# A change to a kernel

A Trainium2 kernel in raw Bass. Each change is traced through the code before it is run; then its result is given, and at the end why.

## The inputs

From the reference program:

~~~python
kernel_name = 'mk_gnn_preln_d4_gnn_r16_9c8155'
~~~

The reference program's inputs, by name, type and shape:

~~~text
x: float32 [3125, 64]
src: int32 [100000]
dst: int32 [100000]
edge_attr_64: float32 [100000, 64]
L0_gnn_W: float32 [8, 64, 64]
L0_gnn_a: float32 [8, 128, 1]
L0_gnn_merge_kernel: float32 [512, 64]
L1_gnn_w1_l: float32 [64, 64]
L1_gnn_b1: float32 [64]
L1_gnn_w1_r: float32 [64, 64]
L1_gnn_w2_l: float32 [64, 64]
L1_gnn_b2: float32 [64]
L1_gnn_w2_r: float32 [64, 64]
L2_gnn_W: float32 [64, 128]
L2_gnn_b: float32 [64]
L3_gnn_W_att: float32 [64, 512]
L3_gnn_att_src: float32 [8, 64]
L3_gnn_att_dst: float32 [8, 64]
L3_gnn_bias_att: float32 [64]
L3_gnn_W1: float32 [64, 128]
L3_gnn_b1: float32 [128]
L3_gnn_W2: float32 [128, 64]
L3_gnn_b2: float32 [64]
L3_gnn_ln1_g: float32 [64]
L3_gnn_ln1_b: float32 [64]
L3_gnn_ln2_g: float32 [64]
L3_gnn_ln2_b: float32 [64]
~~~

## The kernel

This version passes the check below. Parts that the changes do not touch are left out, as marked.

~~~python
import math
from contextlib import ExitStack
import concourse.bass as bass
from concourse import mybir
from concourse.bass import OrderedEngineSet
F32 = mybir.dt.float32
BF16 = mybir.dt.bfloat16
F16 = mybir.dt.float16
I32 = mybir.dt.int32
ALU = mybir.AluOpType
ACT = mybir.ActivationFunctionType
AX = mybir.AxisListType
N, E, F, H = 3125, 100000, 64, 8
P = 125
W = N // P
# ... lines 16 to 31 stand in the diff
EARLY = 2
# ... lines 33 to 39 stand in the diff
TB = (TILES + TILE - 1) // TILE
RING = 12
PACK = 16
FIELD = 8
BLK = 128
J = 16
NW = W * BLK // J
STEPS3 = TILES + NW - 1
KJ = -(-STEPS3 // PACK) * PACK
STEPS = 4
BLOCKS = [(0, 7), (7, 6), (13, 6), (19, 6)]
WIDEST = 7
PAIR = 2
IN_BANK = 4
# ... lines 54 to 56 left out
PART = 64
NP = -(-TILES // PART)
# ... lines 59 to 65 left out
        self.eng, self.sem, self.n = eng, sem, 0
# ... lines 67 to 70 left out
def rounds(nc, eng, step, load, steps, u):
    last = steps // u - 1
    def one_round(q):
        if load:
            values = load(q)
            for j in range(u):
                step(q, j, values[j])
        else:
            for j in range(u):
                step(q, j)
    one_round(0)
    with nc.Fori(1, last, 1, engines=OrderedEngineSet([eng.engine]), hint_back_edge=True) as q:
        one_round(q)
    one_round(last)
def early(q, j, n):
    return isinstance(q, int) and q == 0 and j < n
def over(ap, shape):
    return ap.to_broadcast(list(shape))
class SharedSems:
    def __init__(self, nc, stack, n):
        self.nc, self.used = nc, 0
        self.all = [stack.enter_context(nc.semaphore(f"shared{i}")) for i in range(n)]
        assert [x.num for x in self.all] == list(range(self.all[0].num, self.all[0].num + n))
    def reset(self):
        if self.used:
            first = self.all[0].num
            self.nc.all_engine_barrier(sems_to_clear=range(first, first + self.used))
        self.used = 0
# ... lines 99 to 101 left out
class Scope:
# ... lines 103 to 106 left out
    def sb(self, name, shape, dt=F32):
        return self.stack.enter_context(self.nc.sbuf_tensor(f"{self.tag}_{name}", shape, dt))
    def ps(self, name, shape=(128, 512)):
        return self.stack.enter_context(self.nc.psum_tensor(f"{self.tag}_{name}", list(shape), F32))
    def sem(self, name):
        return self.shared.take()
    def sems(self, name, n):
        return [self.sem(f"{name}{i}") for i in range(n)]
    def pool_dma_sems(self, name, n):
        return [self.stack.enter_context(self.nc.semaphore(f"{self.tag}_{name}{i}")) for i in range(n)]
# ... lines 117 to 121 left out
        last = v.memset(weights[:, i:i + 1], float(2 ** (FIELD + i - 1) if i else 1))
# ... lines 123 to 126 left out
class Unpack:
    def __init__(self, nc, engine, kind, words, count):
        self.nc, self.engine, self.kind, self.words, self.count, self.last = nc, engine, kind, words, count, -1
    def window(self, k):
        assert k == self.last + 1
        self.last = k
        if k % PACK == 0:
            _, values = self.nc.values_load_multi_w_load_instructions(
                self.words[0:1, k // PACK:k // PACK + 1], engines=[self.kind], min_val=0, max_val=2 ** (FIELD + PACK - 1) - 1,
                skip_runtime_bounds_check_because="pack_windows makes words of FIELD + PACK - 1 bits")
# ... lines 137 to 142 left out
    def place(self, k, window, ring):
        low, high = max(0, k - self.count + 1) // ring, min(k, TILES - 1) // ring
        if low == high:
            place = window * -1 + (k - low * ring)
        else:
            past = self.engine.snap(window * -1 + (k - high * ring))
            place = past + (past < 0) * ring
        return self.engine.snap(place).with_bounds(min_val=0, max_val=ring - 1)
# ... lines 151 to 154 left out
def layer_norm(nc, own, s, x, y, relu=True):
# ... lines 156 to 169 left out
    own(v.tensor_tensor(y, s.cen[:, :, :], over(s.var[:, :].unsqueeze(2), (P, W, F)), ALU.mult))
    if relu:
        own(v.tensor_scalar(y, y, 0.0, None, ALU.max))
def norm_root(nc, act, s, n):
    act.wait_ge(s.var_ready, n)
    nc.scalar.activation(s.root[:, :], s.var[:, :], ACT.Sqrt).then_inc(s.root_ready, 1)
def set_up(nc, m, io):
    with ExitStack() as stack:
        s = Scope(nc, stack, "setup", m.shared)
# ... lines 179 to 211 stand in the diff
            own(g.memset(m.ones[:, :], 1.0))
            own(g.affine_select(out=m.upto[:, :], in_=m.ones[:, :], compare_op=ALU.is_ge, fill=0.0,
# ... lines 214 to 220 stand in the diff
            nc.vector.tensor_copy(m.node_iota[:, :], ints[:, :])
            nc.vector.tensor_copy(m.step_iota[:, :], step_ints[:, 0:KV])
            nc.vector.tensor_copy(m.tile_iota[:, :], step_ints[:, :])
            nc.vector.tensor_copy(m.node_row[:, :], step_ints[:, 0:P])
            nc.vector.tensor_copy(m.window_iota[:, :], step_ints[:, 0:J])
            nc.vector.tensor_copy(m.code_iota[:, :].rearrange("p (b d) -> p b d", d=D),
                                  step_ints[0:P, 0:CW].rearrange("p (d b) -> p b d", d=D))
            nc.vector.tensor_copy(m.group_iota[:, :], group_ints[:, :])
# ... lines 229 to 261 stand in the diff
            own(v.scalar_tensor_tensor(mask[:, :], win[:, :], -float(P), key[:, :], ALU.mult, ALU.add))
# ... lines 263 to 276 stand in the diff
                own(v.memset(spare[:, j:KV:DEEP], float(V + j)))
            own(v.tensor_tensor(spare[:, :], spare[:, :], t.window_f[0:1, :], ALU.subtract))
# ... lines 279 to 296 stand in the diff
        tables = Tables(nc, s, m)
        count = Count(nc, s, m)
        block = stack.enter_context(nc.Block())
        tables.write(block, count)
class Count:
# ... lines 302 to 316 stand in the diff
    def uses(q, j):
# ... lines 318 to 355 stand in the diff
        def add(q, j):
            k, b = UV * q + j, j % 2
            dve.wait_ge(self.count_ready, k + 1)
            if early(q, j, 1):
                v.tensor_copy(self.sum[0][:, :, :], self.ps[0][0:P, :, 0:CW // 2]).then_inc(self.sum_ready, 1)
                return
            dve.wait_ge(self.sum_ready, k)
            if not early(q, j, DEEP):
                dve.wait_ge(self.sum_out[j % DEEP], 16 * self.uses(q, j))
            v.scalar_tensor_tensor(self.sum[j % DEEP][:, :, :], self.sum[(j - 1) % DEEP][:, :, :],
                                   m.fine.same[0:P, bass.ds(k, 1)], self.ps[b][0:P, :, 0:CW // 2],
# ... lines 367 to 378 stand in the diff
        rounds(nc, dve, step, None, KV, UV)
        add(KV // UV - 1, UV - 1)
    def act(self, act):
# ... lines 382 to 391 stand in the diff
            act.wait_ge(self.off_ready, k + 1)
            nc.scalar.activation(self.src_hot[b][:, :, :], self.off[b][:, :, :], ACT.Relu, scale=-1.0,
                                 bias=m.ones[0:P, 0:1]).then_inc(self.src_hot_ready, 1)
        rounds(nc, act, step, None, KV, UV)
    def pe(self, pe):
        nc = self.nc
        def step(q, j):
            k, b = UV * q + j, j % 2
            pe.wait_ge(self.src_hot_ready, k + 1)
            pe.wait_ge(self.hot_ready, k + 1)
            if not early(q, j, 2):
                pe.wait_ge(self.sum_ready, k - 1)
            for t in range(T):
                for c in range(2):
                    last = nc.tensor.matmul(self.ps[b][0:P, c, 0:CW // 2], self.src_hot[b][:, t, :],
                                            self.pair_hot[b][:, t, c * (CW // 2):(c + 1) * (CW // 2)],
                                            start=(t == 0), stop=(t == T - 1))
            last.then_inc(self.count_ready, 1)
        rounds(nc, pe, step, None, KV, UV)
class Tables:
    def __init__(self, nc, s, m):
        self.nc, self.s, self.m = nc, s, m
        norm_scratch(s)
        used = DEEP * CW
# ... lines 416 to 425 left out
    def write(self, block, count):
        nc, m, s = self.nc, self.m, self.s
        @block.vector
        def _(dve):
            own = Own(dve, self.own_sem)
            v = nc.vector
            layer_norm(nc, own, s, m.x[:, :, :], m.h[:, :, :])
            v.memset(s.mean[:, 0:1], 0.0).then_inc(self.h_ready, 1)
            dve.wait_ge(self.vec_ready, 1)
            v.tensor_copy(self.vec[:, :], self.ps_v[0:F, 0:2 * H]).then_inc(self.vec_copied, 1)
            dve.wait_ge(self.scores_ready, 1)
            far = self.ps_s[0:P, 0:W * H].rearrange("p (w h) -> p w h", h=H)
            own(v.tensor_scalar(m.far_past[:, :, :], far, -0.8, None, ALU.mult))
            own(v.tensor_scalar(m.far_left[:, :, :], far, -1.0, 2.0, ALU.mult, ALU.add))
            count.dve(dve)
# ... lines 441 to 470 left out
        def _(act):
            norm_root(nc, act, s, 1)
            for c in range(self.chunks):
                act.wait_ge(self.turned, c + 1)
                n = P * (min(4 * c + 4, W) - 4 * c)
                nc.scalar.activation(self.h_turned[:, 4 * c * P:4 * c * P + n], self.ps_t[c % 2][0:F, 0:n],
                                     ACT.Copy).then_inc(self.copied, 1)
            for c in range(self.chunks):
                act.wait_ge(self.rows_ready, c + 1)
                n = P * (min(4 * c + 4, W) - 4 * c)
                for a, scale in enumerate((1.0, 0.2)):
                    nc.scalar.activation(self.score_rows[:, a, 4 * c * P:4 * c * P + n], self.ps_t[c % 2][0:H, 0:n],
                                         ACT.Copy, scale=scale).then_inc(self.rows_copied, 1)
            count.act(act)
        @block.sync
        def _(sp):
            sp.wait_ge(self.rows_copied, 2 * self.chunks)
            sp.dma_start(m.score_rows.rearrange("a h n -> h a n"), self.score_rows).then_inc(self.written, 16)
            count.sp(sp)
            sp.wait_ge(self.written, 16)
def attend(nc, m, tag):
    blocks = [(p, w0, n) for p in range(0, H, PAIR) for w0, n in BLOCKS]
    steps = [(b, w) for b in range(len(blocks)) for w in range(W)]
    with ExitStack() as stack:
        s = Scope(nc, stack, tag, m.shared)
        size, used = WIDEST * P, 0
        z, near, raw, laid = [], [], [], []
        for group, n, columns in ((z, ZS, PAIR * size), (near, 2, 2 * PAIR * size), (raw, RAWS, size), (laid, 2, size)):
# ... lines 499 to 509 left out
        near_in, raw_in = s.sems("near_in", 2), s.sems("raw_in", RAWS)
        h_ready, laid_out, added, bent, raised = (s.sem(n) for n in ("h_ready", "laid_out", "added", "bent", "raised"))
        count_ready, weighed, summed, evicted = (s.sem(n) for n in ("count_ready", "weighed", "summed", "evicted"))
        blank, value_ready, value_copied = s.sem("blank"), s.sem("value_ready"), s.sem("value_copied")
        heads_ready, inv_ready, shared, gathered, kept = (
            s.sem(n) for n in ("heads_ready", "inv_ready", "shared", "gathered", "kept"))
        block = stack.enter_context(nc.Block())
# ... lines 517 to 547 left out
        def _(pool):
            g = nc.gpsimd
            g.memset(value[:, :, :], 0.0).then_inc(blank, 1)
            pool.wait_ge(blank, 1)
            g.memset(value[F:F + 1, :, F:F + 1], 1.0).then_inc(blank, 1)
            pool.wait_ge(blank, 2)
# ... lines 554 to 563 left out
            for k, (b, w) in enumerate(steps):
# ... lines 565 to 568 left out
                g.tensor_copy(laid[k % 2][:, 0:n * P].rearrange("p (b v d) -> p b v d", b=n, d=D),
                              raw[k % RAWS][:, 0:n * P].rearrange("p (v b d) -> p b v d", b=n, d=D)).then_inc(laid_out, 1)
# ... lines 571 to 574 left out
        def _(dve):
# ... lines 576 to 588 left out
            def weigh(k):
# ... lines 590 to 592 left out
                for c in range(2):
                    lo, hi = per * c * P, min(per * (c + 1), n) * P
# ... lines 595 to 622 left out
        def _(act):
# ... lines 624 to 634 left out
            def evict(b):
# ... lines 636 to 639 left out
                whole, rest = n // IN_BANK, n % IN_BANK
# ... lines 641 to 646 left out
            act.wait_ge(blank, 2)
            nc.scalar.activation(value[0:F, :, 0:F], head_ps[0:F, 0, :].rearrange("p (h f) -> p h f", h=H), ACT.Copy).then_inc(value_copied, 1)
# ... lines 649 to 657 left out
        def _(pe):
# ... lines 659 to 671 left out
            def add_up(k):
# ... lines 673 to 677 left out
                for c in range(-(-n // IN_BANK)):
                    lo, hi = c * IN_BANK * P, min((c + 1) * IN_BANK, n) * P
# ... lines 680 to 704 left out
class Counts:
    def __init__(self, nc, stack, m):
# ... lines 707 to 710 left out
        self.first, self.per = [0, n], n
        self.loads = [x for x in range(2 * n) if not n <= x < n + HELD]
# ... lines 713 to 717 left out
        arena = m.arena[0:P, :].rearrange("p (i v c) -> p i v c", i=HELD, c=CW)
        self.sb = [arena[:, i, :, :] for i in range(HELD)]
# ... lines 720 to 722 left out
    def load(self, sp, x):
        w, n = self.chunks[self.order[x]]
        b = self.buffer[x]
        for lo, hi in ((0, WIDE), (WIDE, P)):
# ... lines 727 to 729 left out
def count_sum(nc, m, tag, turn_no, with_tiles=False):
# ... lines 731 to 733 left out
    with ExitStack() as stack:
# ... lines 735 to 737 left out
        ps = [s.ps(f"ps{i}") for i in range(2)]
        turned_ps = [s.ps(f"turned_ps{i}") for i in range(2)]
        h_ready, sums_ready, sums_copied, turned, done = (
            s.sem(n) for n in ("h_ready", "sums_ready", "sums_copied", "turned", "done"))
        tiles = Tiles(nc, s, m) if with_tiles else None
        block = stack.enter_context(nc.Block())
        if tiles:
            @block.gpsimd
            def _(pool):
                tiles.gpsimd(pool)
        @block.sync
        def _(sp):
            for c, x in enumerate(order):
                if c == HELD and tiles:
                    tiles.sp(sp)
                if c >= HELD:
                    sp.wait_ge(sums_ready, c - HELD + 1)
                if x in held.loads and x >= EARLY:
                    held.load(sp, x)
        @block.vector
        def _(dve):
            nc.vector.memset(h_one[:, :, F:F + 1], 1.0)
            nc.vector.tensor_copy(h_one[:, :, 0:F], m.h[:, :, :]).then_inc(h_ready, 1)
            for c, (w, n) in enumerate(chunks):
                if c == 2 and tiles:
                    tiles.find_finish(dve)
                if c == 4 and tiles:
                    tiles.select(dve)
                if c == 6 and tiles:
                    tiles.relate(dve)
                dve.wait_ge(turned, c + 1)
                nc.vector.tensor_copy(m.acc[:, w:w + n, 0:F + 1], turned_ps[c % 2][0:P, 0:n * (F + 1)].rearrange(
                    "p (w f) -> p w f", f=F + 1)).then_inc(done, 1)
        @block.scalar
        def _(act):
            for c, (w, n) in enumerate(chunks):
                act.wait_ge(sums_ready, c + 1)
                if c >= 2:
                    act.wait_ge(turned, c - 1)
                nc.scalar.activation(sums[c % 2][:, 0:n * P], ps[c % 2][0:F + 1, 0:n * P], ACT.Copy).then_inc(sums_copied, 1)
        @block.tensor
        def _(pe):
# ... lines 780 to 789 left out
            for c, x in enumerate(order):
                w, n = chunks[c]
                counts = held.sb[held.buffer[x]]
# ... lines 793 to 807 left out
class Tiles:
# ... lines 809 to 811 left out
        self.src_f, self.key = (s.sb(n, [TILE, TB, TILE]) for n in ("src_float", "key_tiles"))
        self.bounds, self.last = s.sb("bounds", [TILE, W - 1]), s.sb("last_of_tile", [TILE, TB])
        self.flags, self.finish = s.sb("flags", [TILE, TB, W - 1]), s.sb("finish", [TILE, TB])
        self.index_i, self.index = s.sb("index_i", [TILE, TB], I32), s.sb("index", [TILE, TB])
        self.done = [s.sb(f"done{b}", [TILE, KT]) for b in range(TB)]
        self.tile_f, self.window_f = s.sb("tile_f", [TILE, KT]), s.sb("window_f", [TILE, KT])
# ... lines 818 to 820 left out
        self.ps = s.ps("tiles_ps", (128, 2, 512))
        self.cleared, self.loaded, self.step = s.sem("tiles_cleared"), s.sem("tiles_loaded"), s.sem("tiles_step")
        self.to_pe, self.from_pe = s.sem("tiles_operands"), s.sem("tiles_sums")
    def used(self, b):
# ... lines 825 to 830 left out
    def sp(self, sp):
        full = TILE * TILE * (TB - 1)
        whole = self.used(TB - 1) - 1
# ... lines 834 to 843 left out
        own = Own(dve, self.step)
        self.own = own
# ... lines 846 to 873 left out
        v, m, own = self.nc.vector, self.m, self.own
# ... lines 875 to 909 left out
        hot_ready, msg_ready, sums_ready, acc_ready, zeroed = (
            s.sem(n) for n in ("hot_ready", "msg_ready", "sums_ready", "acc_ready", "zeroed"))
# ... lines 912 to 914 left out
        block = stack.enter_context(nc.Block())
# ... lines 916 to 938 left out
        def _(pool):
            nc.gpsimd.memset(m.acc[:, :, 0:F], 0.0).then_inc(zeroed, 1)
            windows3.gpsimd(pool)
            for b in range(batches):
                if b >= RING:
                    pool.wait_ge(sums_ready, finished(b))
                for t in range(tiles_of(b)):
                    k = U * b + t
                    pool.indirect_dma_start(rows[:, b % RING, t, :], None, m.hidden_rows[:, :],
                                            bass.IndirectOffsetOnAxis(ap=m.tile_src[:, k:k + 1], axis=0)
                                            ).then_inc(rows_in[b % RING], 16)
# ... lines 950 to 1045 left out
        block = stack.enter_context(nc.Block())
        @block.vector
        def _(dve):
            own, v = Own(dve, own_sem), nc.vector
            own(v.scalar_tensor_tensor(m.gathered[:, :, :], m.gathered[:, :, :], 0.2, m.gathered[:, :, :], ALU.mult, ALU.max))
            own(v.tensor_tensor(m.x[:, :, :], m.x[:, :, :], m.gathered[:, :, :], ALU.add))
            layer_norm(nc, own, s, m.x[:, :, :], m.h[:, :, :])
        @block.scalar
        def _(act):
            norm_root(nc, act, s, 1)
        @block.sync
        def _(sp):
            for x in range(EARLY):
                m.held.load(sp, x)
# ... lines 1060 to 1069 left out
        block = stack.enter_context(nc.Block())
# ... lines 1071 to 1093 left out
        def _(pe):
            dense.pe_turn(pe, cat, 2 * F)
            dense.pe_out(pe, 2 * F, weight)
        @block.scalar
        def _(act):
            dense.act(act, 2 * F)
            if kind == "last":
                norm_root(nc, act, s, 1)
        if kind == "last":
            @block.sync
            def _(sp):
                sp.wait_ge(rows_ready, 1)
                sp.dma_start(m.hidden_rows[:, :].rearrange("(w p) c -> p w c", p=P), m.h[:, :, :]).then_inc(written, 16)
                sp.wait_ge(written, 16)
# ... lines 1108 to 1118 left out
        self.dst_i, self.key = s.sb("w3_dst", [TILE, TB, TILE], I32), s.sb("w3_key", [TILE, TB, TILE])
        self.block, self.rest = s.sb("w3_block", [TILE, TB, TILE]), s.sb("w3_rest", [TILE, TB, TILE])
# ... lines 1121 to 1123 left out
        self.bounds, self.last = s.sb("w3_bounds", [TILE, NW - 1]), s.sb("w3_last", [TILE, TB])
        self.flags, self.finish = s.sb("w3_flags", [TILE, TB, NW - 1]), s.sb("w3_finish", [TILE, TB])
        self.done = s.sb("w3_done", [TILE, TB, KJ])
        self.tile_f, self.window_f = s.sb("w3_tile_f", [TILE, KJ]), s.sb("w3_window_f", [TILE, KJ])
# ... lines 1128 to 1133 left out
        self.empty, self.place = s.sb("w3_empty", [P, W]), s.sb("w3_place", [P, W])
        self.last_i = s.sb("w3_last_i", [BLK, W], I32)
        self.blank, self.low, self.zero = s.sb("w3_blank", [TILE, 46, 2 * H]), s.sb("w3_low", [1, H]), s.sb("w3_zero", [BLK - P, R3])
        self.ps, self.small = s.ps("w3_ps", (128, 2, 512)), s.ps("w3_small")
        self.cleared, self.loaded, self.step = s.sem("w3_cleared"), s.sem("w3_loaded"), s.sem("w3_step")
        self.to_pe, self.from_pe, self.blanks = s.sem("w3_operands"), s.sem("w3_sums"), s.sem("w3_blanks")
# ... lines 1140 to 1152 left out
        whole = self.used(TB - 1) - 1
# ... lines 1154 to 1181 left out
        own = Own(dve, self.step)
        self.own = own
# ... lines 1184 to 1223 left out
        v, m, own = self.nc.vector, self.m, self.own
# ... lines 1225 to 1241 left out
        before, inside = self.small[0:P, 64:64 + W], self.small[0:P, 128:128 + W]
# ... lines 1243 to 1287 left out
        block = stack.enter_context(nc.Block())
# ... lines 1289 to 1329 left out
        def _(act):
            norm_root(nc, act, s, 1)
            for c in range(chunks):
                act.wait_ge(turned, c + 1)
                n = P * (min(4 * c + 4, W) - 4 * c)
                nc.scalar.activation(h_turned[:, 4 * c * P:4 * c * P + n], ps_t[c % 2][0:F, 0:n], ACT.Copy).then_inc(copied, 1)
        @block.sync
        def _(sp):
            sp.dma_start(m.x_rows.rearrange("(w p) f -> p w f", p=P), m.x[:, :, :]).then_inc(written, 16)
            sp.wait_ge(rows_ready, 1)
            sp.dma_start(m.table3[0:N, :].rearrange("(w p) c -> p w c", p=P), rows[:, :, :]).then_inc(written, 16)
            sp.wait_ge(values_ready, 1)
            sp.dma_start(m.node_values[:, :].rearrange("(w p) c -> p w c", p=P), m.values3[:, :, :]).then_inc(written, 16)
            sp.dma_start(m.node_loop[:, :].rearrange("(w p) h -> p w h", p=BLK), loop[:, :, :]).then_inc(written, 16)
            sp.wait_ge(written, 64)
def part_tiles(p):
    return min(PART, TILES - PART * p)
def attend3(nc, m):
    groups = -(-STEPS3 // STEPS)
    with ExitStack() as stack:
# ... lines 1350 to 1355 left out
        key, same, gate = s.sb("key", [PART, TILE]), s.sb("same", [PART, TILE + 1]), s.sb("gate", [PART, TILE + 1])
        in_first, in_last = s.sb("in_first", [PART, TILE]), s.sb("in_last", [PART, TILE])
        raw = s.sb("raw", [PART, TILE, 2 * H])
        z, top, spare = s.sb("z", [PART, H, TILE]), s.sb("top", [PART, H, TILE]), s.sb("spare", [TILE, H * TILE])
# ... lines 1360 to 1381 left out
        hot_ready, sums_ready, acc_ready = (s.sem(n) for n in ("hot_ready", "sums_ready", "acc_ready"))
        less_ready, loop_exp, loop_turned, select_ready = (s.sem(n) for n in ("less_ready", "loop_exp", "loop_turned", "select_ready"))
        rows_in, base = m.rows_in, list(m.rows_base)
        block = stack.enter_context(nc.Block())
# ... lines 1386 to 1394 left out
        def _(sp):
            def load_keys(p):
# ... lines 1397 to 1401 left out
                first = PART * TILE * p
                whole = n if p + 1 < NP else n - 1
# ... lines 1404 to 1408 left out
            def load_raw(p):
                n, first = part_tiles(p), PART * TILE * p
# ... lines 1411 to 1416 left out
            for p in range(NP):
                if p + 2 < NP:
                    load_keys(p + 2)
                n, first = part_tiles(p), PART * TILE * p
# ... lines 1421 to 1450 left out
        def _(dve):
            own, v = Own(dve, own_sem), nc.vector
            unpack, windows = Unpack(nc, nc.vector, mybir.EngineType.DVE, m.words3, NW), {}
            def prepare(p):
# ... lines 1455 to 1508 left out
                if p:
                    _, values = nc.values_load_multi_w_load_instructions(
                        m.start_step[0:1, p - 1:p], engines=[mybir.EngineType.DVE], min_val=0, max_val=KJ - 1,
                        skip_runtime_bounds_check_because="a tile's last step is under KJ - 1")
# ... lines 1513 to 1523 left out
                v.tensor_tensor(z[N_, :, :], z[N_, :, :], top[N_, :, :], ALU.subtract).then_inc(z_ready, 1)
            def build(g):
# ... lines 1526 to 1533 left out
                last.then_inc(hot_ready, 1)
# ... lines 1535 to 1549 left out
            v.tensor_copy(select[:, :, :], over(m.ident[0:H, 0:H].unsqueeze(2), (H, H, J))).then_inc(select_ready, 1)
# ... lines 1551 to 1566 left out
        def _(pe):
            def turn_far(p):
# ... lines 1569 to 1571 left out
                n, place = part_tiles(p), PART * p % RING3
# ... lines 1573 to 1597 left out
            def sums(g):
                pe.wait_ge(hot_ready, g + 1)
                if g >= 4:
                    pe.wait_ge(acc_ready, STEPS * (g - 3))
                for k in steps_of(g):
                    i, place = k - STEPS * g, unpack.place(k, unpack.window(k), RING3)
# ... lines 1604 to 1622 left out
        def _(act):
            for p in range(NP):
# ... lines 1625 to 1629 left out
                nc.scalar.activation(top_out[0:n].rearrange("p e h -> p h e"), top[0:n, :, :], ACT.Copy).then_inc(top_copied, 1)
                act.wait_ge(att_turned, p + 1)
                place = PART * p % RING3
                nc.scalar.activation(att[:, place:place + n, :].rearrange("p t h -> p h t"),
                                     att_ps[:, :].rearrange("p (h t) -> p h t", h=H)[:, :, 0:n], ACT.Copy).then_inc(att_ready, 1)
# ... lines 1635 to 1640 left out
def finish_layer3(nc, m, io, out):
    with ExitStack() as stack:
# ... lines 1643 to 1654 left out
        loaded = s.sem("loaded")
# ... lines 1656 to 1663 left out
        block = stack.enter_context(nc.Block())
# ... lines 1665 to 1670 left out
        def _(dve):
# ... lines 1672 to 1676 left out
            v.tensor_copy(spread[:, :, :], over(m.ident[0:J, 0:J].unsqueeze(1), (J, H, J))).then_inc(spread_ready, 1)
            for w in range(W):
                o, shape = w * per, (TILE, per, F)
                here, mine = m.acc[:, o:o + per, 0:F], share[w % 2][:, :, :]
                dve.wait_ge(own_spread, w + 1)
                v.tensor_tensor(mine, ps_r[w % 2][:, :].rearrange("p (i f) -> p i f", f=F),
                                over(m.loop3[:, o:o + per].unsqueeze(2), shape), ALU.mult).then_inc(share_used, 1)
                dve.wait_ge(share_used, w + 1)
                own(v.tensor_tensor(here, here, mine, ALU.add))
                v.tensor_tensor(here, here, over(inv[:, o:o + per].unsqueeze(2), shape), ALU.mult).then_inc(acc_ready, 1)
            dve.wait_ge(loaded, 112)
# ... lines 1688 to 1704 left out
        def _(pe):
# ... lines 1706 to 1726 left out
            pe.wait_ge(loaded, 112)
# ... lines 1728 to 1751 left out
        def _(act):
            for w in range(W):
                if w >= 2:
                    act.wait_ge(heads_out, w - 1)
                for a in range(2):
                    act.wait_ge(turned, 2 * w + a + 1)
                    nc.scalar.activation(turned_sb[w % 2][:, :, a * BLK // 2:(a + 1) * BLK // 2].rearrange("f h (i j) -> f i h j", j=J),
                                         ps_t[a][0:F, :].rearrange("f (i h j) -> f i h j", h=H, j=J),
                                         ACT.Copy).then_inc(copied, 1)
            act.wait_ge(loaded, 112)
            norm_root(nc, act, s, 1)
            dense1.act(act, F)
            for c in range(chunks):
                act.wait_ge(ff_psum, c + 1)
                n = P * (min(4 * c + 4, W) - 4 * c)
                nc.scalar.activation(hidden[:, 4 * c * P:4 * c * P + n], ps_t[c % 2][:, 0:n], ACT.Relu,
                                     bias=ff1_b[:, 0:1]).then_inc(ff_ready, 1)
            norm_root(nc, act, s, 2)
        @block.sync
        def _(sp):
            for w in range(W):
                sp.dma_start(own_rows[:, w * per:(w + 1) * per, :],
                             m.table3[w * P:w * P + BLK, :].rearrange("(i j) c -> j i c", j=J)[:, :, 0:F]).then_inc(own_in, 16)
            sp.dma_start(value[:, :, :], io["value3"]).then_inc(loaded, 16)
            sp.dma_start(h[:, :, :], m.table3[0:N, :].rearrange("(w p) c -> p w c", p=P)[:, :, 0:F]).then_inc(loaded, 16)
            sp.dma_start(x[:, :, :], m.x_rows.rearrange("(w p) f -> p w f", p=P)).then_inc(loaded, 16)
            sp.dma_start(vectors[:, :], io["rows"][3:9, :].rearrange("a n -> (a n)").partition_broadcast(P)).then_inc(loaded, 16)
            sp.dma_start(ff1[:, :], io["ff1"]).then_inc(loaded, 16)
            sp.dma_start(ff1_b[:, :], io["ff1_b"]).then_inc(loaded, 16)
            sp.dma_start(ff2[:, :], io["ff2"]).then_inc(loaded, 16)
            sp.wait_ge(result_ready, 1)
            sp.dma_start(out.rearrange("(w p) f -> p w f", p=P), x1[:, :, :]).then_inc(written, 16)
            sp.wait_ge(written, 16)
class Memory:
    pass
def program(nc, io, out):
    m = Memory()
    with ExitStack() as stack:
        def sb(name, shape, dt=F32):
            return stack.enter_context(nc.sbuf_tensor(name, shape, dt))
        def ints(name, shape):
            return sb(name, shape, I32)
        m.ident, m.ones, m.upto = (sb(n, [128, 128]) for n in ("ident", "ones", "upto"))
# ... lines 1795 to 1797 left out
        m.mask3, m.unmask3 = sb("mask3", [TILE, 2 * TB]), sb("unmask3", [TILE, 2 * TB])
        m.first_edge, m.first_tile = ints("first_edge", [P, W]), ints("first_tile", [PART, NP])
        m.found_index, m.values3 = ints("found_index", [NW // 2, 2, J]), sb("values3", [P, W, 2 * H])
        m.loop3 = sb("loop3", [TILE, NW])
        m.rows_in = [stack.enter_context(nc.semaphore(f"rows_in{i}")) for i in range(RING)]
        m.rows_base = [0] * RING
# ... lines 1804 to 1810 stand in the diff
        m.hidden_rows, m.node_values = dram("hidden_rows", (N, F)), dram("node_values", (N, 2 * H))
        m.node_loop, m.found_rows = dram("node_loop", (W * BLK, H)), dram("found_rows", (W * BLK,), I32)
        m.firsts, m.reference = dram("firsts", (E_PAD + N, 2 * H)), dram("reference", (E_PAD + 1, H))
        m.shared = SharedSems(nc, stack, 48)
        with ExitStack() as first:
            def first_sb(name, shape, dt=F32):
                return first.enter_context(nc.sbuf_tensor(name, shape, dt))
# ... lines 1818 to 1821 left out
            m.tile_iota, m.node_row, m.step_iota = (first_sb(n, [TILE, k]) for n, k in (
                ("tile_iota", KT), ("node_row", P), ("step_iota", KV)))
            m.sums = first_sb("sums", [P, W, F + 1])
            m.tile_rel = first.enter_context(nc.sbuf_tensor("tile_rel", [TILE, KT], F32))
            m.tile_words = first.enter_context(nc.sbuf_tensor("tile_words", [1, KT // PACK], I32))
            with ExitStack() as held:
                m.arena = held.enter_context(nc.sbuf_tensor("arena", [128, HELD * AT_ONCE * V // W * CW], F32))
                m.held = Counts(nc, held, m)
                with ExitStack() as layer0:
# ... lines 1831 to 1849 stand in the diff
                    m.gathered = layer0_sb("gathered", [P, W, F])
                    attend(nc, m, "l0")
                    finish_layer0(nc, m)
                    m.acc = m.sums
                count_sum(nc, m, "l1a", 0, with_tiles=True)
                finish_mean(nc, m, "l1a_end", m.sage1[:, :], m.rows[:, 0:F], "hidden")
                count_sum(nc, m, "l1b", 1)
                finish_mean(nc, m, "l1b_end", m.sage2[:, :], m.rows[:, F:2 * F], "last")
            tile_sum(nc, m, "l2", io["edge_attr"])
            finish_mean(nc, m, "l2_end", m.edge_w[:, :], m.rows[:, 2 * F:3 * F], "edges")
# ... lines 1860 to 1862 left out
        finish_layer3(nc, m, io, out)
def kernel(**inputs):
# ... lines 1865 to 1887 left out
    io = {}
    for name, value in arrays.items():
        arrays[name] = np.ascontiguousarray(value)
        io[name] = nc.dram_tensor(name + "_in", value.shape, mybir.dt.from_np(value.dtype), kind="ExternalInput").ap()
# ... lines 1892 to 1895 left out
~~~

## The check

Each version is built for the chip and then run in the instruction-level simulator with its race detector on. The run must end, and the outputs must be finite and agree with the reference within bounds. A version can fail by a data race, a semaphore race, a deadlock, NaN or inf, wrong values, a read of memory that it has not written, or a refusal by the build. The simulator fills memory that was never written with NaN and refuses most reads of bytes that still belong to an earlier tile.

## Change 1, to the kernel above

~~~diff
--- before.py
+++ after.py
@@ -16,16 +16,15 @@
 T = 4
 U = 8
 G = E // (P * T)
-LANES = 128
+ROWS = 100
+EACH = E // ROWS
+HALVES = EACH // (P * T)
 HF = H * F
 D = 25
 V = N // D
 KV = G + V - 1
 UV = 12
 CW = 26 * D
-C = -(-E // LANES)
-REST = E - (LANES - 1) * C
-PADS = LANES * C - E
 FAR = 1.0e30
 AT_ONCE = 2
 HELD = 4
@@ -33,7 +32,6 @@
 WIDE = 112
 BATCH = 16
 DEEP = 6
-TRAIL = DEEP - 1
 TILE = 128
 TILES = (E + TILE - 1) // TILE
 LAST = E - (TILES - 1) * TILE
@@ -179,33 +177,26 @@
         loaded, made, iota_made = s.sem("loaded"), s.sem("made"), s.sem("iota_made")
         ints = s.sb("ints", [P, P], I32)
         step_ints = s.sb("step_ints", [128, KT], I32)
-        group_ints = s.sb("group_ints", [100, 2], I32)
-        blank = s.sem("blank")
+        group_ints = s.sb("group_ints", [ROWS, HALVES], I32)
         block = stack.enter_context(nc.Block())
         @block.sync
         def _(sp):
             loads = [
                 (m.x[:, :, :], io["x"].rearrange("(w p) f -> p w f", p=P)),
-                (m.last_key[:, :], io["dst"].rearrange("(j p e) -> p j e", p=100, e=P * T)[:, :, P * T - 1]),
+                (m.dst_rows[:, :], io["dst"].rearrange("(r e) -> r e", r=ROWS)),
+                (m.src_rows[:, :], io["src"].rearrange("(r e) -> r e", r=ROWS)),
                 (m.wt0[:, :], io["wt0"]), (m.at0[:, :], io["at0"]), (m.merge[:, :, :], io["merge"]),
                 (m.wt3[:, :], io["wt3"]), (m.at3[:, :], io["at3"]),
                 (m.sage1[:, :], io["sage1"]), (m.sage2[:, :], io["sage2"]), (m.edge_w[:, :], io["edge_w"]),
                 (m.rows[:, :], io["rows"][0:3, :].rearrange("a n -> (a n)").partition_broadcast(P)),
             ]
-            sp.wait_ge(blank, 2)
-            for run, edges in ((m.src_run, io["src"]), (m.dst_run, io["dst"])):
-                for lo, hi in ((0, WIDE), (WIDE, LANES - 1)):
-                    loads.append((run[lo:hi, :], edges[lo * C:hi * C].rearrange("(p c) -> p c", c=C)))
-                loads.append((run[LANES - 1:LANES, 0:REST], edges[E - REST:E].rearrange("(p c) -> p c", p=1)))
             for out, in_ in loads:
-                sp.dma_start(out, in_, allow_slow_non_contiguous=in_.shape[0] == 100).then_inc(loaded, 16)
+                sp.dma_start(out, in_).then_inc(loaded, 16)
             sp.wait_ge(loaded, 16 * len(loads))
         @block.gpsimd
         def _(pool):
             own = Own(pool, made)
             g = nc.gpsimd
-            g.memset(m.src_run[:, :], 0).then_inc(blank, 1)
-            g.memset(m.dst_run[:, :], 0).then_inc(blank, 1)
             own(g.memset(m.ident[:, :], 0.0))
             own(g.affine_select(out=m.ident[:, :], in_=m.ident[:, :], compare_op=ALU.not_equal, fill=1.0,
                                 base=0, pattern=[[-1, 128]], channel_multiplier=1))
@@ -214,7 +205,7 @@
                                 base=0, pattern=[[1, 128]], channel_multiplier=-1))
             own(g.iota(ints[:, :], pattern=[[1, P]], base=0, channel_multiplier=0))
             own(g.iota(step_ints[:, :], pattern=[[1, KT]], base=0, channel_multiplier=0))
-            g.iota(group_ints[:, :], pattern=[[100, 2]], base=0, channel_multiplier=1).then_inc(iota_made, 1)
+            g.iota(group_ints[:, :], pattern=[[1, HALVES]], base=0, channel_multiplier=HALVES).then_inc(iota_made, 1)
         @block.vector
         def _(dve):
             dve.wait_ge(iota_made, 1)
@@ -229,33 +220,36 @@
 def order_edges(nc, m):
     with ExitStack() as stack:
         s = Scope(nc, stack, "order", m.shared)
-        finish, done = s.sb("finish", [100, 2]), s.sb("done", [100, 2, KV])
-        last_window = s.sb("last_window", [100, 2])
-        fine_flags = s.sb("fine_flags", [100, 2, V - 1])
+        finish, done = s.sb("finish", [ROWS, HALVES]), s.sb("done", [ROWS, HALVES, KV])
+        last_window = s.sb("last_window", [ROWS, HALVES])
+        fine_flags = s.sb("fine_flags", [ROWS, HALVES, V - 1])
         fine_bounds = s.sb("fine_bounds", [128, V - 1])
-        last_key = s.sb("last_key", [100, 2])
-        key, win, mask = (s.sb(n, [LANES, C]) for n in ("key", "win", "mask"))
-        whole = s.sb("whole", [LANES, C], I32)
-        code = s.sb("code", [LANES, C, 2])
-        spare = s.sb("spare", [1, KV])
-        coded, codes_written = s.sem("coded"), s.sem("codes_written")
+        last_key = s.sb("last_key", [ROWS, HALVES])
+        key, win, mask = (s.sb(n, [ROWS, EACH]) for n in ("key", "win", "mask"))
+        whole = s.sb("whole", [ROWS, EACH], I32)
+        code = s.sb("code", [ROWS, 2, HALVES, T, P])
+        pick = s.sb("pick", [ROWS, HALVES, KV])
+        spare, first = s.sb("spare", [1, KV]), s.sb("first", [P, KV])
+        code_ps = [s.ps(f"code_ps{i}") for i in range(T)]
+        coded, picked, codes_ready, codes_copied = s.sem("coded"), s.sem("picked"), s.sem("codes_ready"), s.sem("codes_copied")
         own_sem, to_pe, from_pe = s.sem("dve_step"), s.sem("operands_ready"), s.sem("sums_ready")
         ps = s.ps("sums")
+        t = m.fine
         block = stack.enter_context(nc.Block())
         @block.vector
         def _(dve):
             own = Own(dve, own_sem)
-            v, t = nc.vector, m.fine
-            own(v.tensor_copy(last_key[:, :], m.last_key[:, :]))
+            v, flat = nc.vector, code[:, :, :, :, :].rearrange("r a h t e -> r a (h t e)")
+            own(v.tensor_copy(last_key[:, :], m.dst_rows[:, :].rearrange("r (h e) -> r h e", h=HALVES)[:, :, P * T - 1]))
             own(v.tensor_scalar(fine_bounds[:, :], m.step_iota[:, 1:V], float(D), None, ALU.mult))
-            own(v.tensor_tensor(fine_flags[:, :, :], over(last_key[:, :].unsqueeze(2), (100, 2, V - 1)),
-                                over(fine_bounds[0:100, :].unsqueeze(1), (100, 2, V - 1)), ALU.is_ge))
+            own(v.tensor_tensor(fine_flags[:, :, :], over(last_key[:, :].unsqueeze(2), (ROWS, HALVES, V - 1)),
+                                over(fine_bounds[0:ROWS, :].unsqueeze(1), (ROWS, HALVES, V - 1)), ALU.is_ge))
             own(v.tensor_reduce(last_window[:, :], fine_flags[:, :, :], AX.X, ALU.add))
             own(v.tensor_tensor(finish[:, :], last_window[:, :], m.group_iota[:, :], ALU.add))
-            for j in range(2):
-                last = v.tensor_scalar(done[:, j, :], m.step_iota[0:100, :], finish[:, j:j + 1], None, ALU.is_gt)
+            for j in range(HALVES):
+                last = v.tensor_scalar(done[:, j, :], m.step_iota[0:ROWS, :], finish[:, j:j + 1], None, ALU.is_gt)
             last.then_inc(to_pe, 1)
-            own(v.tensor_copy(key[:, :], m.src_run[:, :]))
+            own(v.tensor_copy(key[:, :], m.src_rows[:, :]))
             own(v.tensor_scalar(mask[:, :], key[:, :], 1.0 / P, None, ALU.mult))
             own(v.tensor_copy(whole[:, :], mask[:, :]))
             own(v.tensor_copy(win[:, :], whole[:, :]))
@@ -263,14 +257,16 @@
             own(v.scalar_tensor_tensor(win[:, :], mask[:, :], float(P), win[:, :], ALU.is_ge, ALU.add))
             own(v.scalar_tensor_tensor(win[:, :], mask[:, :], 0.0, win[:, :], ALU.is_ge, ALU.add))
             own(v.tensor_scalar(win[:, :], win[:, :], -1.0, float(W - 1), ALU.add, ALU.min))
-            own(v.scalar_tensor_tensor(code[:, :, 0], win[:, :], float(P), key[:, :], ALU.mult, ALU.subtract))
-            own(v.tensor_copy(mask[:, :], m.dst_run[:, :]))
-            v.scalar_tensor_tensor(code[:, :, 1], mask[:, :], float(CW // D), win[:, :], ALU.mult, ALU.add).then_inc(coded, 1)
+            own(v.scalar_tensor_tensor(flat[:, 0, :], win[:, :], float(P), key[:, :], ALU.mult, ALU.subtract))
+            own(v.tensor_copy(mask[:, :], m.dst_rows[:, :]))
+            v.scalar_tensor_tensor(flat[:, 1, :], mask[:, :], float(CW // D), win[:, :], ALU.mult, ALU.add).then_inc(coded, 1)
             dve.wait_ge(from_pe, 1)
             own(v.tensor_scalar(t.group_f[:, :], ps[:, 0:KV], float(G - 1), None, ALU.min))
             own(v.tensor_tensor(t.window_f[:, :], m.step_iota[:, 0:KV], t.group_f[:, :], ALU.subtract))
-            own(v.tensor_copy(t.group[:, :], t.group_f[0:1, :]))
-            own(v.tensor_scalar(t.first[:, :], t.window_f[:, :], float(CW), None, ALU.mult))
+            for j in range(HALVES):
+                last = v.tensor_scalar(pick[:, j, :], t.group_f[0:ROWS, :], m.group_iota[:, j:j + 1], None, ALU.is_equal)
+            last.then_inc(picked, 1)
+            own(v.tensor_scalar(first[:, :], t.window_f[0:P, :], float(CW), None, ALU.mult))
             own(v.memset(t.same[:, 0:1], 0.0))
             own(v.tensor_tensor(t.same[:, 1:KV], t.window_f[:, 1:KV], t.window_f[:, 0:KV - 1], ALU.is_equal))
             for j in range(DEEP):
@@ -279,18 +275,31 @@
             own(v.tensor_tensor(spare[:, 0:KV - 1], spare[:, 0:KV - 1], t.same[0:1, 1:KV], ALU.mult))
             own(v.memset(spare[:, KV - 1:KV], 0.0))
             own(v.tensor_tensor(spare[:, :], spare[:, :], t.window_f[0:1, :], ALU.add))
-            own(v.memset(t.place[:, 0:TRAIL], 0))
-            own(v.tensor_copy(t.place[:, TRAIL:TRAIL + KV], spare[:, :]))
+            own(v.tensor_copy(t.place[:, :], spare[:, :]))
+            for i in range(T):
+                dve.wait_ge(codes_ready, T + i + 1)
+                v.tensor_tensor(t.pair_code[:, i, :], code_ps[i][0:P, 0:KV], first[:, :], ALU.subtract).then_inc(codes_copied, 1)
+        @block.scalar
+        def _(act):
+            for i in range(T):
+                act.wait_ge(codes_ready, i + 1)
+                nc.scalar.activation(t.src_code[:, i, :], code_ps[i][0:P, 0:KV], ACT.Copy).then_inc(codes_copied, 1)
         @block.tensor
         def _(pe):
             pe.wait_ge(to_pe, 1)
-            nc.tensor.matmul(ps[:, 0:KV], m.ones[0:100, :], done[:, 0, :], start=True, stop=False)
-            nc.tensor.matmul(ps[:, 0:KV], m.ones[0:100, :], done[:, 1, :], start=False, stop=True).then_inc(from_pe, 1)
-        @block.sync
-        def _(sp):
-            sp.wait_ge(coded, 1)
-            sp.dma_start(m.codes[:, :].rearrange("(p c) a -> p c a", p=LANES), code[:, :, :]).then_inc(codes_written, 16)
-            sp.wait_ge(codes_written, 16)
+            for j in range(HALVES):
+                last = nc.tensor.matmul(ps[:, 0:KV], m.ones[0:ROWS, :], done[:, j, :], start=(j == 0), stop=(j == HALVES - 1))
+            last.then_inc(from_pe, 1)
+            pe.wait_ge(coded, 1)
+            pe.wait_ge(picked, 1)
+            for a in range(2):
+                for i in range(T):
+                    if a:
+                        pe.wait_ge(codes_copied, i + 1)
+                    for j in range(HALVES):
+                        last = nc.tensor.matmul(code_ps[i][0:P, 0:KV], code[:, a, j, i, :], pick[:, j, :],
+                                                start=(j == 0), stop=(j == HALVES - 1))
+                    last.then_inc(codes_ready, 1)
 def count_and_tables(nc, m):
     with ExitStack() as stack:
         s = Scope(nc, stack, "l0tab", m.shared)
@@ -302,15 +311,13 @@
     def __init__(self, nc, s, m):
         self.nc, self.m = nc, m
         used = DEEP * CW + 3 * N
-        self.codes = [m.arena[0:P, used + 2 * T * i:used + 2 * T * (i + 1)].rearrange("p (t a) -> p t a", a=2) for i in range(DEEP)]
-        used += DEEP * 2 * T
         self.pair_hot = [s.sb(f"pair_hot{i}", [P, T, CW], BF16) for i in range(2)]
         self.src_hot = [s.sb(f"src_hot{i}", [P, T, P], BF16) for i in range(2)]
         self.off = [m.arena[0:P, used + T * P * i:used + T * P * (i + 1)].rearrange("p (t e) -> p t e", t=T) for i in range(2)]
         self.off_ready, self.src_hot_ready = s.sem("off_ready"), s.sem("src_hot_ready")
         self.sum = [m.arena[0:P, i * CW:(i + 1) * CW].rearrange("p (a c) -> p a c", a=2) for i in range(DEEP)]
         self.ps = [s.ps(f"count_ps{i}", (128, 2, 512)) for i in range(2)]
-        self.codes_in, self.sum_out = s.sems("codes_in", DEEP), s.sems("sum_out", DEEP)
+        self.sum_out = s.sems("sum_out", DEEP)
         self.hot_ready = s.sem("hot_ready")
         self.count_ready, self.sum_ready, self.go = s.sem("count_ready"), s.sem("sum_ready"), s.sem("count_go")
     @staticmethod
@@ -318,38 +325,20 @@
         return q * (UV // DEEP) + j // DEEP
     def sp(self, sp):
         nc, m = self.nc, self.m
-        def store(q, j, v):
+        def store(q, j, place):
             sp.wait_ge(self.sum_ready, UV * q + j + 1)
             sp.sem_inc(self.go, 1)
-            sp.dma_start(m.counts[bass.ds(v, 1), :, :].rearrange("v i c -> i (v c)"),
+            sp.dma_start(m.counts[bass.ds(place, 1), :, :].rearrange("v i c -> i (v c)"),
                          self.sum[j % DEEP][:, :, :].rearrange("p a c -> p (a c)")).then_inc(self.sum_out[j % DEEP], 16)
-        def step(q, j, values):
-            k = UV * q + j
-            g, place = values
-            if not early(q, j, DEEP):
-                sp.wait_ge(self.hot_ready, k - DEEP + 1)
-                sp.sem_inc(self.go, 1)
-                sp.wait_ge(self.off_ready, k - DEEP + 1)
-                sp.sem_inc(self.go, 1)
-            sp.dma_start(self.codes[j % DEEP][:, :, :],
-                         m.codes[bass.ds(g * (P * T), P * T), :].rearrange("(p t) a -> p t a", t=T)
-                         ).then_inc(self.codes_in[j % DEEP], 16)
-            if not early(q, j, TRAIL):
-                pq, pj = (q, j - TRAIL) if j >= TRAIL else (q - 1, UV + j - TRAIL)
-                store(pq, pj, place)
         def load(q):
-            groups = self.values(m.fine.group, UV * q, G)
-            return list(zip(groups, self.values(m.fine.place, UV * q, V + DEEP)))
-        rounds(nc, sp, step, load, KV, UV)
-        places = self.values(m.fine.place, KV, V + DEEP, TRAIL)
-        for j in range(UV - TRAIL, UV):
-            store(KV // UV - 1, j, places[j - UV + TRAIL])
+            return self.values(m.fine.place, UV * q, V + DEEP)
+        rounds(nc, sp, store, load, KV, UV)
         for j in range(DEEP):
             sp.wait_ge(self.sum_out[j], 16 * (KV // DEEP))
     def values(self, table, k, n, count=UV):
         _, values = self.nc.values_load_multi_w_load_instructions(
             table[0:1, bass.ds(k, count)], engines=[mybir.EngineType.SP], min_val=0, max_val=n - 1,
-            skip_runtime_bounds_check_because="order_edges counts groups and windows within their bounds")
+            skip_runtime_bounds_check_because="order_edges counts windows within their bounds")
         return values
     def dve(self, dve):
         nc, m, v = self.nc, self.m, self.nc.vector
@@ -367,12 +356,11 @@
                                    ALU.mult, ALU.add).then_inc(self.sum_ready, 1)
         def step(q, j):
             k, b = UV * q + j, j % 2
-            dve.wait_ge(self.codes_in[j % DEEP], 16 * (self.uses(q, j) + 1))
             if not early(q, j, 2):
                 dve.wait_ge(self.count_ready, k - 1)
             for t in range(T):
-                last = v.tensor_scalar(self.pair_hot[b][:, t, :], m.code_iota[:, :], m.fine.first[0:P, bass.ds(k, 1)],
-                                       self.codes[j % DEEP][:, t, 1:2], ALU.add, ALU.is_equal)
+                last = v.tensor_scalar(self.pair_hot[b][:, t, :], m.code_iota[:, :], m.fine.pair_code[:, t, bass.ds(k, 1)], None,
+                                       ALU.is_equal)
             last.then_inc(self.hot_ready, 1)
             if not early(q, j, 1):
                 add(*((q, j - 1) if j else (q - 1, UV - 1)))
@@ -382,10 +370,9 @@
         nc, m = self.nc, self.m
         def step(q, j):
             k, b = UV * q + j, j % 2
-            act.wait_ge(self.codes_in[j % DEEP], 16 * (self.uses(q, j) + 1))
             for t in range(T):
                 last = nc.scalar.activation(self.off[b][:, t, :], m.node_iota[:, :], ACT.Abs,
-                                            bias=self.codes[j % DEEP][:, t, 0:1])
+                                            bias=m.fine.src_code[:, t, bass.ds(k, 1)])
             last.then_inc(self.off_ready, 1)
             if not early(q, j, 2):
                 act.wait_ge(self.count_ready, k - 1)
@@ -1804,7 +1791,6 @@
         m.src, m.dst = io["src"], io["dst"]
         def dram(name, shape, dt=F32):
             return nc.dram_tensor(name, shape, dt, kind="Internal").ap()
-        m.codes = dram("codes", (E + PADS, 2))
         m.counts = dram("counts", (V + DEEP, P, CW))
         m.score_rows, m.table3 = dram("score_rows", (2, H, N)), dram("table3", (N + BLK - P, R3))
         m.x_rows = dram("x_rows", (N, F))
@@ -1831,19 +1817,19 @@
                     def layer0_sb(name, shape, dt=F32):
                         return layer0.enter_context(nc.sbuf_tensor(name, shape, dt))
                     m.wt0, m.at0, m.merge = layer0_sb("wt0", [F, HF]), layer0_sb("at0", [F, 2 * H]), layer0_sb("merge", [F, H, F])
-                    m.last_key = layer0_sb("last_key", [100, 2], I32)
                     m.node_iota = layer0_sb("node_iota", [P, P])
-                    m.group_iota = layer0_sb("group_iota", [100, 2])
+                    m.group_iota = layer0_sb("group_iota", [ROWS, HALVES])
                     m.far_past, m.far_left = layer0_sb("far_past", [P, W, H]), layer0_sb("far_left", [P, W, H])
                     with ExitStack() as early:
                         def early_sb(name, shape, dt=F32):
                             return early.enter_context(nc.sbuf_tensor(name, shape, dt))
-                        m.src_run, m.dst_run = early_sb("src_run", [LANES, C], I32), early_sb("dst_run", [LANES, C], I32)
+                        m.src_rows, m.dst_rows = early_sb("src_rows", [ROWS, EACH], I32), early_sb("dst_rows", [ROWS, EACH], I32)
                         m.code_iota = early_sb("code_iota", [P, CW], F16)
                         m.fine = Memory()
-                        m.fine.group_f, m.fine.window_f, m.fine.first, m.fine.same = (
-                            early_sb(f"fine_{n}", [128, KV]) for n in ("group_f", "window_f", "first", "same"))
-                        m.fine.group, m.fine.place = early_sb("fine_group", [1, KV], I32), early_sb("fine_place", [1, KV + TRAIL], I32)
+                        m.fine.group_f, m.fine.window_f, m.fine.same = (
+                            early_sb(f"fine_{n}", [128, KV]) for n in ("group_f", "window_f", "same"))
+                        m.fine.src_code, m.fine.pair_code = (early_sb(f"fine_{n}", [P, T, KV]) for n in ("src_code", "pair_code"))
+                        m.fine.place = early_sb("fine_place", [1, KV], I32)
                         set_up(nc, m, io)
                         order_edges(nc, m)
                         count_and_tables(nc, m)
~~~

### Trace

1. Hunks in order.
 - Constants: LANES, C, REST, PADS, TRAIL go; ROWS=100, EACH=1000, HALVES=2 come.
 - set_up: `src_run`/`dst_run` become `src_rows`/`dst_rows`; the `blank` semaphore, its memsets and its wait go; `group_ints` has a new iota.
 - order_edges: `code` is [100,2,2,4,125]; new `pick`, `first`, four `code_ps` banks, semaphores `picked`, `codes_ready`, `codes_copied`; a new scalar block; PE gets 16 more matmuls; the DMA to DRAM `codes` goes.
 - Count: the `codes` ring, `codes_in` and the trailing store go; DVE and ACT read `pair_code` and `src_code`.
 - program: DRAM `codes` goes; `fine.src_code` and `fine.pair_code` [125,4,324] come; `place` shrinks to [1,324].

2. Constants: P*T=500, G=200, V=125, KV=324, UV=12 (27 rounds), CW=650. EACH//(P*T)=2 agrees with HALVES.

3. set_up. Does anything read unwritten bytes? Both row tensors are filled whole by `rearrange("(r e) -> r e", r=ROWS)`, 100×1000 = E, so no padding needs a memset. The removed `sp.wait_ge(blank, 2)` goes with both of its increments. The load list now has 12 entries, and the final wait is 16*len(loads)=192. This closes.

4. Group numbering. Row r, half h holds edges 1000r+500h onward, so group 2r+h. The iota `pattern=[[1, HALVES]], ... channel_multiplier=HALVES` gives 2r+h, from 0 to 199. `last_key` takes element 499 of each half, the last edge of that group. `done` is summed over 100 rows by two matmuls into `ps[:, 0:KV]`, start on j=0 and stop on j=1. This has the same meaning as the former 100p numbering.

5. Selection arithmetic. `pick[r,j,k]` is 1 where group_f[k]=2r+j, exactly one (r,j) per k. The matmul uses lhsT [100,125], rhs [100,324] and output [125,324]: 1296 bytes, within one bank. The result is code[r,a,j,i,p], the code of edge i*125+p of the group. The former layout put edge 4p+t there; src and dst move together, so the counts do not change.
 The largest second code is about 3124*26+24=81248, exact in fp32 if the product is. `pair_code` = code − 650·window lies in 0..649 for edges of the window. Comparing `code_iota` with it equals the old comparison of iota+first with code. Edges outside the window match nothing.

6. Operands. `code_ps[i]` is PSUM, read by ACT and DVE only. DVE's subtract has one PSUM tensor and one SBUF tensor, and the Trainium skill's PSUM page permits one PSUM tensor input. Five banks are in use of 8. The activation bias `m.fine.src_code[:, t, bass.ds(k, 1)]` is a [125,1] fp32 operand at a run-time offset, the form that DVE already takes for `same`.

7. Operand readiness. PE waits `coded` 1 and `picked` 1. `flat[:, 0, :]` is done under `own` before the `coded` write. Both `pick` halves precede the increment on the second one, on an in-order engine. `first` goes through `own` before the subtract. These close.

8. Reuse of `code_ps[i]`. For a=0 PE writes banks 0..3 and raises `codes_ready` to 4. ACT does `act.wait_ge(codes_ready, i + 1)`, copies, and `.then_inc(codes_copied, 1)`. For a=1 PE does `pe.wait_ge(codes_copied, i + 1)` and rewrites bank i, raising `codes_ready` to 5+i. DVE does `dve.wait_ge(codes_ready, T + i + 1)`, subtracts, and also does `.then_inc(codes_copied, 1)`.
 Question: does `codes_copied` ≥ i+1 mean that ACT has copied bank i?
 - i=0: before any a=1 matmul, `codes_ready` is at most 4, so DVE is still waiting for 5. The count of 1 can only be ACT's. Sound.
 - i=1: PE finishes a=1 i=0 and `codes_ready` is 5. DVE may subtract bank 0 and raise `codes_copied`. With ACT having done only bank 0, the count is 1 (ACT) + 1 (DVE) = 2. PE's wait for 2 passes while ACT may not have read bank 1.
 - i=2: 3 can be ACT 1+DVE 2, or ACT 2+DVE 1, or ACT 3.
 - i=3: 4 can be ACT 1+DVE 3, and so on.
 Nothing orders DVE's first increment after ACT's second. DVE depends on ACT only through PE's i=0 wait, which needs one ACT copy.

9. Does other DVE work force an order? After `picked`, DVE has `first`, `same`, six strided memsets, the `spare` operations and `place` before its loop. That is more than a dozen operations with waits on `own_sem`, so DVE will probably arrive after ACT's four copies. That is timing only: ACT waits on `codes_ready`, not DVE's steps. The architecture page of the Trainium skill says that engines run in parallel and synchronise only through semaphores. In the likely schedule the values come out right, yet the waits for 2, 3 and 4 can be met by increments of two engines. The consequence of the wrong meeting would be PE overwriting a bank that ACT is reading, or ACT copying second codes.

10. Could it hang? ACT's copies need only a=0 results, and each DVE subtract follows its PE matmul. `codes_copied` reaches 8 in all. No cycle.

11. Count. `store` k waits `sum_ready` k+1 and sends buffer k%6; DVE's rewrite at k waits `sum_out` 16*(2q+j//6). At k=12 that is 32: stores 0 and 6 done. At k=323 (q=26, j=11) it is 16*53. The final wait is 16*54, for 54 stores per buffer. DVE at k needs the store of k−6, which needs `sum_ready` k−5: no cycle. `place` is read at 12q..12q+11, last 312..323, within 324. PE's and DVE's waits on `count_ready` and `hot_ready` are unaffected. The codes wait removed from ACT goes with its DMA; `src_code` was finished in the earlier block.

12. `off` in the arena starts 48 floats lower, at 13275, ending at 14275 of 26000 columns. The space total cannot be formed because allocations are left out; the lasting growth is about 9.5 KB, partly from the two new code tables.

13. Weighing. Selection, numbering, stores and operands close. The finding is step 8: `codes_copied` is incremented by both ACT and DVE while PE waits on its intermediate values 2, 3 and 4. Waits that either engine's increment can meet are a semaphore race, reached in order_edges before any output. The resulting PSUM overlap would be its consequence, and wrong values appear only on an unlikely schedule. The forecast is a report of a semaphore race; a pass remains possible if the detector judges only the order that actually occurs.

Verdict before the run: it fails with a semaphore race (chance of passing: 14 in 100).

### Result

The version failed with a semaphore race.

~~~text
SemaphoreRace: DVE (I-190) increments semaphore 115:shared3 from 4 to 5 and is not ordered after PE (I-226)'s wait for it >= 2, which can be met by Activation (I-202) (incremented it to 2) and also by this update: on hardware the wait may pass after either.
~~~

## Trying a fix

Step 8 of the trace found this fault. Semaphore 115:shared3 is `codes_copied`: Activation (I-202) raised it to 2, PE (I-226) waits for >= 2, and DVE (I-190) raised it from 4 to 5. PE needs a count of ACT's copies alone; DVE's subtracts belong on `own_sem`.

~~~diff
--- before.py
+++ after.py
@@ -279,5 +279,5 @@
             for i in range(T):
                 dve.wait_ge(codes_ready, T + i + 1)
-                v.tensor_tensor(t.pair_code[:, i, :], code_ps[i][0:P, 0:KV], first[:, :], ALU.subtract).then_inc(codes_copied, 1)
+                own(v.tensor_tensor(t.pair_code[:, i, :], code_ps[i][0:P, 0:KV], first[:, :], ALU.subtract))
         @block.scalar
         def _(act):
~~~

With DVE's increments gone, `codes_copied` ends at 4 and each of PE's waits for 1 to 4 names exactly one ACT copy. No printed wait needs DVE's four, and `own` keeps each subtract counted on DVE's own semaphore without a new allocation. What remains at risk is what the first message hid: exactness of the fp32 selection matmuls and the run-time bias offset on ACT. The steps on Count close, so a pass is likely. Chance of passing: 80 in 100.

The patched version passed the check.

The pass confirms the cause: with the DVE increments gone, no race on `codes_copied` is reported, and the selection arithmetic, the run-time bias offset and the space total pass too. This cures the fault; the patched version was not run on a chip. The change is kept whole. `Own` is partly left out, so whether DVE also waits after each subtract cannot be read here; the cure does not rest on it, only on the subtracts no longer incrementing `codes_copied`. The printed code shows no other place to mend.

## Why change 1 failed

The rule comes from the message: a wait for at least a count is a race when an increment that it did not mean can meet it and is ordered neither after the wait nor after the increments that it counted. Before the change the codes went through DRAM, and there was no `code_ps` bank to guard.

A chip can be harmed (not run): PE could write a bank that ACT is reading, which the Trainium skill's PSUM page calls a collision with wrong data, or ACT could copy second codes.

The trace in hindsight. The forecast was right, and step 8 decided it. Step 4 is false in "the former 100p numbering": the old iota, `pattern=[[100, 2]]` with `channel_multiplier=1`, gave p + 100j; the conclusion that the sum keeps its meaning stands. The result settles the doubt of step 13, whether only the order that occurs is judged: all four ACT increments had been made before DVE's first, and the race was still reported. It also bears out step 9, that DVE's earlier work is timing and no order. Step 12 left the space total open because allocations are not printed; the build accepted it, and the patched version passed with the same allocations.

To carry over. When a buffer is reused and more than one engine increments the semaphore that guards it, take each wait on an intermediate value in turn. Every increment that the wait does not count and that can meet it must be ordered after the wait, or after the increments that it counts. If one is ordered after neither, give it another semaphore or add the missing order.
